# A change to a kernel

A Trainium2 kernel in Tile for eight cores. Each change is traced through the code before it is run; then its result is given, and at the end why.

## The reference

~~~python
import numpy as np
import jax
import jax.numpy as jnp
def _softmax(x, axis=-1):
    return jax.nn.softmax(x, axis=axis)
def _gelu(x):
    return jax.nn.gelu(x, approximate=True)
def _silu(x):
    return jax.nn.silu(x)
def _sigmoid(x):
    return jax.nn.sigmoid(x)
def _layernorm(x, axis=-1, eps=1e-05):
    m = jnp.mean(x, axis=axis, keepdims=True)
    v = jnp.var(x, axis=axis, keepdims=True)
    return (x - m) / jnp.sqrt(v + eps)
def _scatter_add(tgt, idx, src, axis=0):
    return tgt.at[idx].add(src)
def _segment_sum(src, seg, n):
    return jax.ops.segment_sum(src, seg, n)
kernel_name = 'mk_adj_resnorm_d2_adj_r2_a623fd'
def setup_float32(seed: int=0):
    np.random.seed(seed)
    _w = jnp.asarray
    def _rec_inputs():
        import jax
        import jax.numpy as jnp
        _gk = jax.random.key(0)
        x = -0.000929 + 1 * jax.random.normal(jax.random.fold_in(_gk, 1), (8192, 64), jnp.float32)
        _a = jax.random.bernoulli(jax.random.fold_in(_gk, 2), 0.000488281, (8192, 8192))
        _a = jnp.logical_or(_a, jnp.swapaxes(_a, -1, -2))
        _a = jnp.logical_or(_a, jnp.eye(8192, dtype=bool))
        _af = _a.astype(jnp.float32)
        adj = _af
        return (x, adj)
    x, adj = _rec_inputs()
    def _L0_gnn_setup():
        import jax, jax.numpy as jnp
        import numpy as np
        N, D_IN, D_OUT = (8192, 64, 64)
        AVG_DEG = 32.0
        L2_EPS = 1e-12
        key = jax.random.key(0)
        kx, ka, kw, kb = jax.random.split(key, 4)
        X = jax.random.normal(kx, (N, D_IN), dtype=jnp.float32)
        adj = (jax.random.uniform(ka, (N, N)) < AVG_DEG / N).astype(jnp.float32)
        bound = 1.0 / np.sqrt(2 * D_IN)
        W = jax.random.uniform(kw, (2 * D_IN, D_OUT), dtype=jnp.float32, minval=-bound, maxval=bound)
        b = jax.random.uniform(kb, (D_OUT,), dtype=jnp.float32, minval=-bound, maxval=bound)
        return {'X': X, 'adj': adj, 'W': W, 'b': b}
    _L0_gnn_all = _L0_gnn_setup()
    _L0_gnn_in = {k: v for k, v in _L0_gnn_all.items() if k in ('W', 'b')}
    del _L0_gnn_all
    def _L1_gnn_setup():
        import jax, jax.numpy as jnp
        import numpy as np
        N = 8192
        F = 64
        O = 64
        key = jax.random.key(0)
        k1, k2, k3 = jax.random.split(key, 3)
        features = jax.random.normal(k1, (N, F), dtype=jnp.float32)
        adj = jax.random.uniform(k2, (N, N), dtype=jnp.float32)
        W = jax.random.normal(k3, (O, 2 * F), dtype=jnp.float32)
        return {'features': features, 'adj': adj, 'W': W}
    _L1_gnn_all = _L1_gnn_setup()
    _L1_gnn_in = {k: v for k, v in _L1_gnn_all.items() if k in ('W',)}
    del _L1_gnn_all
    return {'x': x, 'adj': adj, 'L0_gnn_W': _L0_gnn_in['W'], 'L0_gnn_b': _L0_gnn_in['b'], 'L1_gnn_W': _L1_gnn_in['W']}
def reference_float32(x, adj, L0_gnn_W, L0_gnn_b, L1_gnn_W):
    import jax
    import jax.numpy as jnp
    def _L0_gnn_ref(X, adj, W, b):
        import jax, jax.numpy as jnp
        import numpy as np
        N, D_IN, D_OUT = (8192, 64, 64)
        AVG_DEG = 32.0
        L2_EPS = 1e-12
        deg = jnp.clip(jnp.sum(adj, axis=1, keepdims=True) + 1.0, 1.0, None)
        h_neigh = (adj @ X + X) / deg
        concat = jnp.concatenate([X, h_neigh], axis=1)
        z = concat @ W + b
        out = jax.nn.relu(z)
        norm = jnp.linalg.norm(out, axis=1, keepdims=True)
        return out / jnp.maximum(norm, L2_EPS)
    def _L1_gnn_ref(features, adj, W):
        import jax, jax.numpy as jnp
        import numpy as np
        N = 8192
        F = 64
        O = 64
        deg = jnp.sum(adj, axis=1, keepdims=True)
        neigh = adj @ features / (deg + 1.0)
        data = jnp.concatenate([features, neigh], axis=-1)
        return data @ W.T
    x = _layernorm(x + _L0_gnn_ref(x, adj, L0_gnn_W, L0_gnn_b), axis=-1)
    x = _layernorm(x + _L1_gnn_ref(x, adj, L1_gnn_W), axis=-1)
    return x
_drawn_inputs = setup_float32
def setup_float32(seed=0):
    import zlib
    import numpy as np
    out = dict(_drawn_inputs(seed))
    spreads = {}
    factors = {'L0_gnn_b': 2.874}
    for name, (base, spread) in spreads.items():
        noise = np.random.default_rng([zlib.crc32(name.encode()), seed]).standard_normal(out[name].shape)
        drawn = base * np.exp(spread * noise) if base else spread * noise
        out[name] = jnp.asarray(drawn.astype(out[name].dtype))
    for name, factor in factors.items():
        out[name] = (out[name] * factor).astype(out[name].dtype)
    return out
def setup_inputs():
    return {k: jnp.asarray(v).astype(jnp.bfloat16) for k, v in setup_float32(0).items()}
def reference(**inputs):
    out = reference_float32(**{k: v.astype(jnp.float32) for k, v in inputs.items()})
    return jax.tree.map(lambda v: v.astype(jnp.bfloat16), out)
~~~

## The kernel

This version passes the check below.

~~~python
from concourse import mybir, masks
import concourse.bass as bass
from concourse.libnrt import PhysicalAddress, get_dma_mask_from_physical, logical_to_physical_core_id
def input_shard_spec():
    return {"adj": (("core_a", "core_b", "hbm"), None), "x": (("core_a", "core_b", "hbm"), None)}
def kernel(tc, ins, outs):
    nc = tc.nc
    bf, f32 = mybir.dt.bfloat16, mybir.dt.float32
    OP = mybir.AluOpType
    AF = mybir.ActivationFunctionType
    x, adj, W0, b0, W1 = (ins[k] for k in ("x", "adj", "L0_gnn_W", "L0_gnn_b", "L1_gnn_W"))
    out = outs[0]
    GROUPS = [list(range(8))]
    NB = 32
    adj_r = adj[:, :].rearrange("(hr g i l) (a c) -> hr l g a i c", hr=2, g=4, i=32, l=4, a=4)
    adj_v = adj[:, :].rearrange("(hr gp g i l) (a s h c) -> hr l h gp a i g s c", hr=2, gp=2, g=2, i=32, l=4, a=4, s=2, h=2)
    x_v = x[:, :].rearrange("(h p l) f -> p h (l f)", h=2, p=128)
    out_v = out[:, :].rearrange("(c h p l) f -> h p c (l f)", c=8, h=2, p=128)
    ENG = {mybir.EngineType.DVE, mybir.EngineType.PE, mybir.EngineType.Activation, mybir.EngineType.Pool, mybir.EngineType.SP}
    with (
        tc.tile_pool(name="const", bufs=1) as cp,
        tc.tile_pool(name="ld", bufs=4) as lp,
        tc.tile_pool(name="adjT", bufs=1) as ap_,
        tc.tile_pool(name="work", bufs=3) as wp,
        tc.tile_pool(name="pset", bufs=1, space=bass.MemoryType.PSUM) as pset,
        tc.tile_pool(name="pacc", bufs=2, space=bass.MemoryType.PSUM) as pacc,
        tc.tile_pool(name="pm", bufs=2, space=bass.MemoryType.PSUM) as pm,
    ):
        xo = cp.tile([128, 8, 64], bf, name="xo")
        w0s = cp.tile([64, 2, 64], bf, name="w0s")
        w1r = cp.tile([64, 128], bf, name="w1r")
        bias = cp.tile([128, 64], bf, name="bias")
        nc.sync.dma_start(out=xo[:].rearrange("p (h l) f -> p h (l f)", h=2), in_=x_v)
        nc.scalar.dma_start(out=w0s[:], in_=W0[:, :].rearrange("(t k) n -> k t n", t=2))
        eps = cp.tile([128, 1], f32, name="eps")
        warm = cp.tile([128, 1], f32, name="warm")
        nc.vector.memset(eps[:], 1e-5)
        nc.scalar.activation(out=warm[:], in_=eps[:], func=AF.Sqrt)
        nc.scalar.dma_start(out=bias[:], in_=b0[None, :].to_broadcast([128, 64]))
        nc.scalar.dma_start(out=w1r[:], in_=W1[:, :])
        yall = [cp.tile([128, 8, 64], bf, name=f"ya{k}") for k in range(8)]
        xw = cp.tile([128, 8, 8, 65], bf, name="xw")
        og = [cp.tile([128, 8, 256], bf, name=f"og{h}") for h in range(2)]
        xwo = cp.tile([128, 8, 65], bf, name="xwo")
        z0 = cp.tile([128, 8, 64], f32, name="z0")
        d2 = cp.tile([128, 8], f32, name="d2")
        e2 = cp.tile([128, 8], f32, name="e2")
        identb = cp.tile([128, 128], bf, name="identb")
        identf = cp.tile([128, 128], f32, name="identf")
        zero = cp.tile([128, 128], bf, name="zero")
        w1c = cp.tile([64, 2, 64], f32, name="w1c")
        ob = [cp.tile([128, 4, 64], bf, name=f"ob{h}") for h in range(2)]
        ms_cm = tc.manual_schedule(engines=ENG)
        ms_cm.__enter__()
        masks.make_identity(nc, identb[:])
        masks.make_identity(nc, identf[:])
        cc_cm = tc.collective(replica_groups=GROUPS, shared_outs=[y[:] for y in yall] + [xw[:], og[0][:], og[1][:]], sems=11)
        cc = cc_cm.__enter__()
        nc.gpsimd.memset(xwo[:, :, 64:65], 1.0)
        nc.vector.memset(zero[:], 0.0)
        xto_p = pset.tile([64, 8, 128], bf, name="xto_p", tag="s0")
        xto = cp.tile([64, 8, 128], bf, name="xto")
        for k in range(8):
            nc.tensor.transpose(out=xto_p[:, k, :], in_=xo[:, k, :], identity=identb[:])
        nc.scalar.copy(out=xto[:, 0:4, :], in_=xto_p[:, 0:4, :])
        nc.vector.tensor_copy(out=xto[:, 4:8, :], in_=xto_p[:, 4:8, :])
        zo_p = [pset.tile([128, 8, 64], f32, name=f"zo_p{t}", tag=f"s{1 + t}") for t in range(2)]
        for t in range(2):
            for k in range(8):
                nc.tensor.matmul(out=zo_p[t][:, k, :], lhsT=xto[:, k, :], rhs=w0s[:, 1 - t, :], start=True, stop=True)
        nc.scalar.copy(out=xwo[:, 0:4, 0:64], in_=zo_p[0][:, 0:4, :])
        nc.vector.tensor_copy(out=xwo[:, 4:8, 0:64], in_=zo_p[0][:, 4:8, :])
        inc = cc.remote_dma_broadcast_einops(
            xw[:].rearrange("p e k f -> p (e k f)"), xwo[:].rearrange("p k f -> p (k f)"), remote_sem=cc.sems[8],
            repeat="R (m e) f -> S (R m) (e f)", sizes={"e": 8},
        )
        cc.wait_inc(cc.sems[8], inc, acquire=[xw[:]])
        def setup2():
            nc.vector.tensor_tensor(
                out=z0[:], in0=zo_p[1][:], in1=bias[:].unsqueeze(1).to_broadcast([128, 8, 64]), op=OP.add
            )
            wcen = cp.tile([64, 2, 64], f32, name="wcen")
            st, mv = cp.tile([64, 2, 6], f32, name="wst"), cp.tile([64, 2, 2], f32, name="wmv")
            w1p = pm.tile([64, 2, 64], f32, name="w1p", tag="m")
            nc.vector.tensor_copy(out=wcen[:, 0, :], in_=w1r[:, 64:128])
            nc.vector.tensor_tensor(out=wcen[:, 1, :], in0=w1r[:, 0:64], in1=identf[0:64, 0:64], op=OP.add)
            for t in range(2):
                nc.vector.bn_stats(out=st[:, t, :], in_=wcen[:, t, :])
            for t in range(2):
                nc.vector.bn_aggr(out=mv[:, t, :], in_=st[:, t, :])
            for t in range(2):
                nc.vector.tensor_scalar(out=wcen[:, t, :], in0=wcen[:, t, :], scalar1=mv[:, t, 0:1], scalar2=None, op0=OP.subtract)
            for t in range(2):
                nc.tensor.transpose(out=w1p[:, t, :], in_=wcen[:, t, :], identity=identf[0:64, 0:64])
            nc.scalar.copy(out=w1c[:], in_=w1p[:])
            for j in range(4):
                acc2.append(pset.tile([128, 512], f32, name=f"acc2{j}", tag=f"s{j}"))
                nc.tensor.matmul(out=acc2[j][:, 0:128], lhsT=zero[:], rhs=zero[:], start=True, stop=False, skip_group_check=True)
        acc2 = []
        def a2(rb):
            return acc2[rb // 2][:, 64 * (rb % 2):64 * (rb % 2) + 64]
        adjT = [ap_.tile([128, NB, 128], f32, name=f"aT{k}") for k in range(8)]
        aTb = [
            t[:].rearrange("p t i -> p (t i)").bitcast(bf).rearrange("p (t i two) -> p t i two", t=NB, two=2) for t in adjT
        ]
        st8 = [dict() for _ in range(8)]
        def wt(rb, name, shape, dt=f32):
            st8[rb][name] = wp.tile(shape, dt, name=name)
            return st8[rb][name]
        def load_t(rb, j):
            A = lp.tile([128, 2, 2, 256], f32, name="A")
            if rb < 7 or j < 2:
                nc.sync.dma_start(out=A[:].rearrange("p g s c -> p (g s c)").bitcast(bf), in_=adj_r[rb // 4, rb % 4, j])
            else:
                for g in range(2):
                    for c in range(2):
                        nc.sync.dma_start(out=A[:, g, c].bitcast(bf), in_=adj_v[rb // 4, rb % 4, j - 2, 1][:, :, g, c])
            st8[rb][j] = A
        def tr(rb, j, half):
            A = st8[rb][j]
            if rb < 7 or j < 2:
                nc.vector.transpose(
                    out=adjT[rb][:, 16 * half:16 * half + 16, 32 * j:32 * j + 32].rearrange("p t (s m) -> p t s m", s=2),
                    in_=A[:].rearrange("p s h (m t) -> h p t s m", t=16)[half],
                )
            else:
                t0 = 16 * (j - 2) + 8 * half
                nc.vector.transpose(
                    out=adjT[rb][:, t0:t0 + 8, 64:128].rearrange("p t (g i) -> p t g i", g=2),
                    in_=A[:].rearrange("p g s (m t) -> p t g (s m)", t=16)[:, 8 * half:8 * half + 8],
                )
        def cols(rb, k, e):
            return aTb[rb][:, 16 * (k // 4) + 2 * e + k % 4 // 2, :, k % 2]
        def l1(rb, h, lo=0, hi=8):
            if (h, lo) == (0, 0):
                st8[rb]["acc"] = pacc.tile([128, 65], f32, name="acc")
                nc.tensor.matmul(out=st8[rb]["acc"][:], lhsT=identb[:], rhs=xwo[:, rb, :], start=True, stop=False)
            acc = st8[rb]["acc"]
            for e in range(lo, hi):
                for k in range(4 * h, 4 * h + 4):
                    nc.tensor.matmul(
                        out=acc[:], lhsT=cols(rb, k, e), rhs=xw[:, e, k, :], start=False, stop=(k == 7 and e == 7)
                    )
        def ln_a0(rb):
            d1 = wt(rb, "d1", [128, 1])
            nc.vector.tensor_scalar(out=d1[:], in0=st8[rb]["acc"][:, 64:65], scalar1=1.0, scalar2=None, op0=OP.max)
        def ln_a(rb, fast):
            acc, d1 = st8[rb]["acc"], st8[rb]["d1"]
            z, zr = wt(rb, "z", [128, 64]), wt(rb, "zr", [128, 64])
            sq, ss, rn = wt(rb, "sq", [128, 64]), wt(rb, "ss", [128, 1]), wt(rb, "rn", [128, 1])
            nc.vector.scalar_tensor_tensor(out=z[:], in0=z0[:, rb, :], scalar=d1[:], in1=acc[:, 0:64], op0=OP.mult, op1=OP.add)
            nc.scalar.activation(out=zr[:], in_=z[:], func=AF.Relu)
            if fast:
                nc.vector.scalar_tensor_tensor(out=sq[:], in0=z[:], scalar=0.0, in1=z[:], op0=OP.max, op1=OP.mult, accum_out=ss[:])
            else:
                nc.scalar.activation(out=sq[:], in_=zr[:], func=AF.Square, accum_out=ss[:])
            nc.scalar.activation(out=rn[:], in_=ss[:], func=AF.Sqrt)
            nc.scalar.copy(out=d2[:, rb:rb + 1], in_=acc[:, 64:65])
            nc.gpsimd.tensor_scalar(out=e2[:, rb:rb + 1], in0=d2[:, rb:rb + 1], scalar1=d2[:, rb:rb + 1], scalar2=1e-5, op0=OP.mult, op1=OP.mult)
        def ln_n(rb, eng):
            n, e1 = wt(rb, "n", [128, 1]), wt(rb, "e1", [128, 1])
            nc.vector.scalar_tensor_tensor(
                out=n[:], in0=st8[rb]["d1"][:], scalar=1e-12, in1=st8[rb]["rn"][:], op0=OP.mult, op1=OP.max
            )
            eng.tensor_scalar(out=e1[:], in0=n[:], scalar1=n[:], scalar2=1e-5, op0=OP.mult, op1=OP.mult)
        def ln_b(rb):
            u = wt(rb, "u", [128, 64])
            nc.vector.scalar_tensor_tensor(
                out=u[:], in0=xo[:, rb, :], scalar=st8[rb]["n"][:], in1=st8[rb]["zr"][:], op0=OP.mult, op1=OP.add
            )
        def ln_c(rb):
            s = st8[rb]
            st, rs = wt(rb, "st", [128, 6]), wt(rb, "rs", [128, 1])
            nc.vector.bn_stats(out=st[:], in_=s["u"][:].unsqueeze(2).to_broadcast([128, 64, 2]))
            nc.scalar.activation(out=rs[:], in_=st[:, 2:3], func=AF.Sqrt, scale=1.0 / 64, bias=s["e1"][:])
        def ln_d(rb):
            nc.vector.reciprocal(out=st8[rb]["rs"][:], in_=st8[rb]["rs"][:])
        def pe_t(rb):
            ut_p = pm.tile([64, 128], f32, name="ut_p", tag="m")
            nc.tensor.transpose(out=ut_p[:], in_=st8[rb]["u"][:], identity=identf[:])
            st8[rb]["ut_p"] = ut_p
        def act_ut(rb):
            ut, ut_p = wt(rb, "ut", [64, 128]), st8[rb]["ut_p"]
            nc.scalar.copy(out=ut[:], in_=ut_p[:])
        def pe_y(rb):
            y_p = pm.tile([128, 64], f32, name="y_p", tag="m")
            nc.tensor.matmul(out=y_p[:], lhsT=st8[rb]["ut"][:], rhs=w1c[:, 0, :], start=True, stop=True)
            st8[rb]["y_p"] = y_p
        def send_y(rb):
            y_p = st8[rb]["y_p"]
            ymine = wt(rb, "ymine", [128, 64], bf)
            nc.scalar.activation(out=ymine[:], in_=y_p[:], func=AF.Copy, scale=st8[rb]["rs"][:])
            ya = yall[rb]
            inc = cc.remote_dma_broadcast_einops(
                ya[:].rearrange("p e f -> p (e f)"), ymine[:], remote_sem=cc.sems[rb],
                repeat="R (m e) f -> S (R m) (e f)", sizes={"e": 8},
            )
            cc.wait_inc(cc.sems[rb], inc, acquire=[ya[:]])
        def pe_s0(rb):
            rd = wt(rb, "rd", [128, 1])
            nc.gpsimd.tensor_scalar(out=rd[:], in0=st8[rb]["rs"][:], scalar1=d2[:, rb:rb + 1], scalar2=None, op0=OP.mult)
        def pe_s1(rb):
            s_p = pm.tile([128, 64], f32, name="s_p", tag="m")
            nc.tensor.matmul(out=s_p[:], lhsT=st8[rb]["ut"][:], rhs=w1c[:, 1, :], start=True, stop=True)
            st8[rb]["s_p"] = s_p
        def act_own(rb):
            s_p = st8[rb]["s_p"]
            own = wt(rb, "own", [128, 64], bf)
            nc.scalar.activation(out=own[:], in_=s_p[:], func=AF.Copy, scale=st8[rb]["rd"][:])
        def pe_s2(rb):
            nc.tensor.matmul(out=a2(rb), lhsT=identb[:], rhs=st8[rb]["own"][:], start=False, stop=False, skip_group_check=True)
        def l2(k, rb):
            for e in range(8):
                nc.tensor.matmul(
                    out=a2(rb), lhsT=cols(rb, k, e), rhs=yall[k][:, e, :],
                    start=False, stop=(k == 7 and e == 7), skip_group_check=True,
                )
        for rb in range(8):
            for g in range(4):
                load_t(rb, g)
        pid = nc.sync.partition_id()
        def run(kq):
            for k, q in kq:
                l2(k, q)
        done = set()
        SLOW, FAST = (0, 1, 3, 3, 4, 5), (0, 1, 2, 2, 3, 4)
        STEPS = [[h + d for d in (SLOW if p < 5 else FAST)] for p, h in enumerate((11, 19, 27, 35, 42, 50, 58))]
        SENT = [st[5] // 2 for st in STEPS]
        SLOT = 46
        WAIT = [3, 3, 3, 3, 3, 2, 0]
        def todo(s):
            return [
                (k, q) for k in range(7) for q in range(8)
                if (k, q) not in done and s >= SENT[k] + WAIT[k] and s >= 4 * q + (3 if q < 7 else 2 + k // 4)
            ]
        def pairs(r):
            done.update(r)
            run(r)
        def dve(step):
            for p in range(7):
                for j in range(6):
                    if step == STEPS[p][j]:
                        (ln_a0, lambda p: ln_a(p, p >= 5), lambda p: ln_n(p, nc.gpsimd), ln_b, ln_c, ln_d)[j](p)
                        if j == 4:
                            pe_t(p)
                            act_ut(p)
        left = 0
        for s in range(31):
            t, j = divmod(s, 4)
            left = SLOT + min(0, left)
            for half in range(2):
                tr(t, j, half)
                dve(2 * s + half)
            if s == 2:
                setup2()
            if t < 7 and j == 3:
                left -= 64
                l1(t, 0)
            r = todo(s)[:max(0, left // 8)]
            pairs(r[:2])
            for p in range(6):
                if s == STEPS[p][4] // 2:
                    pe_y(p)
                    pe_s1(p)
                    left -= 18
                if s == SENT[p]:
                    send_y(p)
                    pe_s0(p)
                    act_own(p)
            if t < 7 and j == 3:
                l1(t, 1)
            if t == 7 and j == 2:
                l1(t, 0)
                left -= 32
            for p in range(6):
                if s == SENT[p] + 1:
                    pe_s2(p)
            pairs(r[2:])
            left -= 8 * len(r)
        tr(7, 3, 0)
        dve(62)
        l1(7, 1, 0, 4)
        pe_y(6)
        send_y(6)
        pe_s0(6)
        tr(7, 3, 1)
        l1(7, 1, 4, 8)
        ln_a0(7)
        ln_a(7, True)
        r = todo(31)
        r.sort(key=lambda kq: (kq[0] == 6, kq))
        pairs(r[:6])
        pe_s1(6)
        act_own(6)
        ln_n(7, nc.vector)
        ln_b(7)
        ln_c(7)
        ln_d(7)
        pe_s0(7)
        pairs(r[6:10])
        pe_t(7)
        act_ut(7)
        pairs(r[10:12])
        pe_y(7)
        send_y(7)
        pe_s1(7)
        act_own(7)
        pe_s2(6)
        pairs(r[12:])
        pe_s2(7)
        assert len(done) == 56
        run([(7, q) for q in range(8)])
        n2 = [dict() for _ in range(4)]
        def stat(j):
            s = n2[j]
            s["st"] = cp.tile([128, 2, 3], f32, name=f"st2{j}")
            s["rs"] = cp.tile([128, 2], f32, name=f"rs2{j}")
            s["nb"] = cp.tile([128, 2], f32, name=f"nb2{j}")
            nc.vector.bn_stats(
                out=s["st"][:].rearrange("p h c -> p (h c)"), in_=acc2[j][:, 0:128].rearrange("p (h f) -> p f h", h=2)
            )
            for h in range(2):
                nc.scalar.activation(
                    out=s["rs"][:, h:h + 1], in_=s["st"][:, h, 2:3], func=AF.Sqrt, scale=1.0 / 64,
                    bias=e2[:, 2 * j + h:2 * j + h + 1],
                )
        def norm(j):
            s = n2[j]
            nc.vector.reciprocal(out=s["rs"][:], in_=s["rs"][:])
            if j < 3:
                nc.vector.scalar_tensor_tensor(
                    out=s["nb"][:], in0=s["st"][:, :, 1], scalar=-1.0, in1=s["rs"][:], op0=OP.mult, op1=OP.mult
                )
            for h in range(2):
                o = ob[j // 2][:, 2 * (j % 2) + h, :]
                if h == 0 or j == 3:
                    nc.vector.tensor_scalar(
                        out=o, in0=a2(2 * j + h), scalar1=s["st"][:, h, 1:2], scalar2=s["rs"][:, h:h + 1],
                        op0=OP.subtract, op1=OP.mult,
                    )
                else:
                    nc.scalar.activation(
                        out=o, in_=a2(2 * j + h), func=AF.Identity, scale=s["rs"][:, h:h + 1], bias=s["nb"][:, h:h + 1]
                    )
        def send(h):
            for arm in tc.SwitchCoreId([mybir.EngineType.Pool], n=128):
                rank = arm.logical % 8
                dst = logical_to_physical_core_id(arm.logical - rank)
                to = PhysicalAddress.from_phys(dst)
                mask = get_dma_mask_from_physical(int(arm) % 128, dst)
                cc.remote_dma(
                    og[h][:, rank, :], ob[h][:].rearrange("p a f -> p (a f)"), remote_sem=cc.sems[9 + h],
                    pid=to.pnc, routing_id=to.rid, dma_engine_mask=mask,
                )
                if rank == 0:
                    total = sum(
                        bin(get_dma_mask_from_physical(logical_to_physical_core_id(arm.logical + r), dst)).count("1")
                        for r in range(8)
                    )
                    cc.wait_inc(cc.sems[9 + h], total, acquire=[og[h][:]])
        stat(0)
        stat(1)
        norm(0)
        stat(2)
        norm(1)
        send(0)
        stat(3)
        norm(2)
        norm(3)
        send(1)
        cc_cm.__exit__(None, None, None)
        ms_cm.__exit__(None, None, None)
        with tc.If(pid == 0):
            for h in range(2):
                nc.sync.dma_start(out=out_v[h], in_=og[h][:])
~~~

## The check

Each version is built for the chip and then run in the instruction-level simulator with its race detector on. The run must end, and the outputs must be finite and agree with the reference within bounds. A version can fail by a data race, a semaphore race, a deadlock, NaN or inf, wrong values, a read of memory that it has not written, or a refusal by the build. The simulator fills memory that was never written with NaN and refuses most reads of bytes that still belong to an earlier tile. Tile gives a tile its slot at its first write; tiles of one tag take their slots in the order in which the code first writes them, while other ready work may be reordered; a deadlock over slots is found when the kernel is built.

## Change 1, to the kernel above

~~~diff
--- before.py
+++ after.py
@@ -219,13 +219,20 @@
             for g in range(4):
                 load_t(rb, g)
         pid = nc.sync.partition_id()
+        junk = [pset.tile([128, 512], f32, name="junk", tag="s3")]
+        def spin(n):
+            for _ in range(n):
+                nc.tensor.matmul(
+                    out=junk[-1][:, 256:320], lhsT=identb[:], rhs=identb[:, 0:64], start=True, stop=True, skip_group_check=True
+                )
         def run(kq):
             for k, q in kq:
                 l2(k, q)
         done = set()
         SLOW, FAST = (0, 1, 3, 3, 4, 5), (0, 1, 2, 2, 3, 4)
-        STEPS = [[h + d for d in (SLOW if p < 5 else FAST)] for p, h in enumerate((11, 19, 27, 35, 42, 50, 58))]
+        STEPS = [[h + d for d in (SLOW if p < 5 else FAST)] for p, h in enumerate((11, 19, 27, 35, 43, 51, 59))]
         SENT = [st[5] // 2 for st in STEPS]
+        SPIN = 28
         SLOT = 46
         WAIT = [3, 3, 3, 3, 3, 2, 0]
         def todo(s):
@@ -253,6 +260,7 @@
                 dve(2 * s + half)
             if s == 2:
                 setup2()
+                junk.append(acc2[3])
             if t < 7 and j == 3:
                 left -= 64
                 l1(t, 0)
@@ -277,6 +285,10 @@
                     pe_s2(p)
             pairs(r[2:])
             left -= 8 * len(r)
+            if s == 0:
+                spin(95)
+            elif 3 < s < 24 and j < 3:
+                spin(max(0, left - (SLOT - SPIN)))
         tr(7, 3, 0)
         dve(62)
         l1(7, 1, 0, 4)
~~~

### Trace

1. The diff, hunk by hunk.
 - Hunk 1a adds `junk = [pset.tile([128, 512], f32, name="junk", tag="s3")]` (one PSUM bank, pool `pset`, tag `s3`) and `spin(n)`: n matmuls of `identb` by `identb[:, 0:64]` into columns 256:320 of `junk[-1]`, `start=True, stop=True`.
 - Hunk 1b changes the STEPS bases from `42, 50, 58` to `43, 51, 59` for p = 4, 5, 6. SENT follows. `SPIN = 28` is new.
 - Hunk 2 appends `acc2[3]` to `junk` after `setup2()` at s = 2.
 - Hunk 3 calls `spin(95)` at s = 0 and `spin(max(0, left - 18))` for s = 4..23 with j < 3.

2. Slots for `junk`. PSUM use is tags s0..s3 at bufs=1 (4 banks), `pacc` 2 and `pm` 2, so 8 banks before and after. Tag `s3` was used only by `acc2[3]`, because `xto_p` has s0 and `zo_p` has s1 and s2. The first write of `junk` is at s = 0 and the first write of `acc2[3]` is in `setup2` at s = 2. Could the second wait for ever? The old tile's accessors are the 95 matmuls at s = 0 only. At s = 1, 2 and 3 no spin runs, and from s = 4 `junk[-1]` is `acc2[3]`. The release precedes the new write on the same PE queue, so there is no cycle and no read of a stale tile.

3. Legality of the spin matmul. `lhsT` is [128, 128] bf16, `rhs` is [128, 64] bf16, and the output is 64 fp32 columns in one bank at bytes 1024..1279. `identb` is written by `masks.make_identity(nc, identb[:])` long before. Nothing reads columns 256:320: `stat` reads `acc2[j][:, 0:128]` and `norm` reads `a2`, which for rb = 6, 7 is columns 0:64 and 64:128. No engine other than PE touches this bank until `stat(3)`, so there is no bank conflict.

4. Does `start=True` in the bank of `acc2[3]` destroy a partial sum? The Trainium skill, in its PSUM page, says a `first_mm` matmul clears the written bits of the whole 2 KiB bank on the quadrants it writes, keeps the data, and that a later matmul without it overwrites where the bit is clear. The question is therefore whether any term of a2(6) or a2(7) lands before the last spin. `todo` requires `s >= 4 * q + (3 if q < 7 else 2 + k // 4)`: q = 6 gives s >= 27 and q = 7 gives s >= 30. `pe_s2(6)` and `pe_s2(7)` come in the tail. The last possible spin is s = 22, since s = 23 has j = 3. Before that columns 0:128 of the bank hold only the zero product from `setup2`. The first l2 matmul on a2(6) then meets clear bits, overwrites zeros over all 64 columns and sets its bits; the next ones add. The same holds for a2(7) in disjoint columns. With a zero seed, overwriting and adding agree. Closed.

5. Do spins disturb `l1`? The open accumulator sits in a `pacc` bank, and the spin's zero region is one `pset` bank. The accumulators `acc2[0..2]` lie in other banks as well. Closed. Counts: for s = 4..23 at most 46 - 18 = 28 spins per slot, and `max(0, ...)` covers a negative `left`.

6. STEPS for p = 4 (SLOW): before [42,43,45,45,46,47], after [43,44,46,46,47,48]. SENT goes from 23 to 24. l1(4) ends in s = 19, before `ln_a0(4)` at step 43 (s = 21). `pe_y(4)` runs at s = 47 // 2 = 23, after `dve(47)` has issued `ln_c`, `pe_t` and `act_ut`. `send_y(4)` runs at s = 24, after `dve(48)` issued `ln_d(4)`. `todo` admits k = 4 from s = 27. In order.

7. STEPS for p = 5 (FAST, since p < 5 is false): before [50,51,52,52,53,54], after [51,52,53,53,54,55]. l1(5) ends in s = 23; `ln_a0(5)` is in s = 25. Both `pe_y(5)` (54 // 2 = 27) and `send_y(5)` (55 // 2 = 27) fall at s = 27. Do the two `pm` slots suffice? `ut_p` is released by `act_ut`; `y_p` and `s_p` then fill two slots, and `send_y` and `act_own` read them before any later `ut_p(6)`. `dve(55)` precedes `send_y(5)` in the body. `pe_s2(5)` follows at s = 28 and k = 5 pairs from s = 29. Closed.

8. STEPS for p = 6 (FAST): before [58,59,60,60,61,62], after [59,60,61,61,62,63]. Which steps are actually visited? The loop is `for s in range(31)` with `dve(2 * s + half)`, so the values are 0..61. After it comes `tr(7, 3, 0)` and `dve(62)`. The last hunk's context shows `dve(62)` unchanged and followed by `l1(7, 1, 0, 4)`. No call passes 63.
 - Step 59 (s = 29, half 1): `ln_a0(6)`.
 - Step 60: `ln_a(6, True)`.
 - Step 61: `ln_n(6, nc.gpsimd)` and `ln_b(6)`.
 - Step 62: `ln_c(6)`, then `pe_t(6)` and `act_ut(6)`.
 - Step 63: `ln_d(6)`, never issued.

9. Is the reciprocal of block 6 done elsewhere? The tail calls `ln_d(7)` directly but has no `ln_d(6)`. `ln_d` is the only first-layer writer of 1/rs: `nc.vector.reciprocal(out=st8[rb]["rs"][:], in_=st8[rb]["rs"][:])`. So `st8[6]["rs"]` keeps what `ln_c` wrote, the square root of the variance of u plus e1. The tile is written, so its readers meet neither NaN nor an unwritten read, and the Activation write is ordered before the later readers by Tile's tracking.

10. Effect. `send_y(6)` runs `activation(out=ymine[:], in_=y_p[:], func=AF.Copy, scale=st8[rb]["rs"][:])`, which multiplies by the standard deviation instead of its inverse. `pe_s0(6)` forms rd = rs * d2 from the same value, so `own` for block 6 is wrong too. The factor is the square of the standard deviation. Here u = x*n + zr, where n is the norm of the relu of an unnormalised sum over about 9 neighbours plus the own term; n is well above 1, so the factor is far from 1. The broadcast carries the false `yall[6]` to every core. One eighth of all node rows enters every neighbour sum `l2(6, q)` with this weight, and rows of block 6 have their own term inflated against the other neighbours. The final norm removes a common scale only, not a wrong relative weight between terms. Values remain finite.

11. Remaining places. SENT[6] = 63 // 2 = 31, as before, so `todo(31)` admits k = 6 with WAIT 0. All 56 pairs are reached at s = 31 and `assert len(done) == 56` holds. The `send_y(6)` broadcast and its `wait_inc` are still issued once, so semaphore counts do not move. `pe_y(6)` follows `act_ut(6)` from `dve(62)`. No hang follows.

12. Weighing. The spin matmuls with `start=True` in the accumulator's bank looked riskiest, and the `todo` bound of s >= 27 closes them. The certain fault, on every schedule, is the dropped `ln_d(6)`: step 63 is scheduled while `dve` stops at 62. The build and run should end cleanly, and the outputs should be finite but far from the reference.

Verdict before the run: it gives wrong values (chance of passing: 3 in 100).

### Result

The version gave wrong values.

~~~text
AssertionError: relative error 9.949459e-01 > 2e-2
assert 0.9949458892268278 < 0.02
~~~

## Trying a fix

Steps 8 to 10 found this fault: the relative error 9.949459e-01 against 2e-2 comes from `ln_d(6)`, due at step 63 while calls stop at `dve(62)`. The repair supplies `dve(63)` before `send_y(6)` and `pe_s0(6)`, keeping base 59 and the spins.

~~~diff
--- before.py
+++ after.py
@@ -292,4 +292,5 @@
         tr(7, 3, 0)
         dve(62)
+        dve(63)
         l1(7, 1, 0, 4)
         pe_y(6)
~~~

`dve(63)` matches only `STEPS[6][5]`, so the reciprocal of block 6 runs once, after the Sqrt of `ln_c(6)` and before both readers of `rs`. No tile, PSUM slot or semaphore count is added. The remaining risk is a second numerical fault under the first: the spins clear bits in the bank of `acc2[3]`, but they end at s = 22, before q = 6 opens at s = 27, over a zero seed. Passing is very likely. Chance of passing: 95 in 100.

The patched version passed the check.

The run confirms that the missing `ln_d(6)` was the whole failure; the patched version was not run on a chip. `dve(63)` cures the fault and keeps base 59 and every spin. A direct `ln_d(6)` at that place would do the same. The patch leaves a different order on the Vector engine: no `tr` now stands between `ln_c(6)` and `ln_d(6)`, where `tr(7, 3, 0)` stood before the change.

## Why change 1 failed

The rule is the code's own: `dve` issues a stage only when its argument equals that stage's entry in `STEPS`, and nothing checks that every entry is met. Base 58 protected the kernel before the change, since its last entry was also the argument of the last call. The skipped instruction is absent from the program, so a chip would compute the same wrong weight (not run).

The trace in hindsight. Step 8 decided it by setting the entries of block 6 against the calls that end at 62, and steps 9 and 10 carried the missing reciprocal to finite wrong values. Step 10's size for `n`, "well above 1", was an estimate and no run shows it. The clean end of build and run settles the slot question of step 2 and the hang question of step 11 for the checker. The patched version keeps the spins with `start=True` and passes, which bears out step 4: the last possible spin is at s = 22, while q = 6 opens at 27 and q = 7 at 30, over zeros.

To carry over. When the entries of a step table that dispatches stages by equality are shifted, check that every entry of each row is an argument the dispatcher is called with before that stage's result is read, hand-written tail calls included, and look for a direct call of any stage left over.
